# A change to a kernel

A Trainium2 kernel in raw Bass for eight cores. Each change is traced through the code before it is run; then its result is given, and at the end why.

## The inputs

From the reference program:

~~~python
kernel_name = 'mk_seq_postln_d1_jaxref_1024_2b0b7f'
~~~

The reference program's inputs, by name, type and shape, before any split over the cores:

~~~text
L0_attn_x: float32 [4, 4096, 1024]
L0_attn_W_in: float32 [1024, 3072]
L0_attn_b_in: float32 [3072]
L0_attn_k0: float32 [1, 1024, 128]
L0_attn_k1: float32 [1, 1024, 128]
L0_attn_gamma: float32 [1024]
L0_attn_beta: float32 [1024]
L0_attn_W_out: float32 [1024, 1024]
L0_attn_b_out: float32 [1024]
L0_ffn_norm1_w: float32 [1024]
L0_ffn_w1: float32 [4096, 1024]
L0_ffn_act_scale: float32 [1]
L0_ffn_act_bias: float32 [1]
L0_ffn_norm2_w: float32 [4096]
L0_ffn_w2: float32 [1024, 4096]
~~~

## The kernel

This version passes the check below. Parts that the changes do not touch are left out, as marked.

~~~python
import numpy as np
import ml_dtypes
import concourse.bass as bass
import concourse.mybir as mybir
from concourse.bass_utils import run_bass_kernel_spmd
F32 = mybir.dt.float32
BF16 = mybir.dt.bfloat16
F16 = mybir.dt.float16
OP = mybir.AluOpType
ACT = mybir.ActivationFunctionType
AX = mybir.AxisListType.X
BFnp = ml_dtypes.bfloat16
D = 1024
OPROJ = 3072
HID = 4096
KS = 128
TILE = 128
NHALO = 2
NT = 16
NALL = NHALO + NT
NW1T = HID // TILE
NW2T = D // TILE
NWELEM = float(HID * D)
_TAPS = ()
_LOCKSTEP = False
_TRIG_NAMES = ("wf1a", "wf1b", "wf2a", "wf2b", "winv1", "nwinv1", "winv2",
               "mc", "mi", "mb")
def _phase_pair(phase_int, sgn):
    P = np.mod(phase_int, 256).astype(np.int64)
    S = np.asarray(sgn, np.float64).copy()
    quarter = (P % 64 == 0)
    v0 = np.select([P == 0, P == 64, P == 128, P == 192], [0.0, 1.0, 0.0, -1.0])
    S = np.where(quarter, S * v0, S)
    P = np.where(quarter, 64, P)
    return P.astype(np.float32), S.astype(np.float32)
def _host_consts():
    N = 256
# ... lines 38 to 40 left out
    def put(name, phase, sgn):
        P, S = _phase_pair(phase, np.broadcast_to(np.asarray(sgn, np.float64),
                                                  P0.shape))
        c["P_" + name] = P
        c["SGN_" + name] = S
# ... lines 46 to 81 left out
_CONST_SPECS = (
# ... lines 83 to 89 left out
_TRIG_SBUF_DT = {"mc": F32, "mi": F32, "mb": F32}
_ENGS = ("tensor", "vector", "scalar", "gpsimd", "sync")
_DMA_LANES = {"DS": 12, "DQ": 6}
_SEMS = (("T", "V", "S", "Q")
         + tuple(f"DS{i}" for i in range(_DMA_LANES["DS"]))
         + tuple(f"DQ{i}" for i in range(_DMA_LANES["DQ"])))
_OWNER = {"T": "tensor", "V": "vector", "S": "scalar", "Q": "gpsimd"}
class Sch:
    def __init__(self):
        self.ops = {e: [] for e in _ENGS}
        self.cnt = {s: 0 for s in _SEMS}
        self.dma_rr = {"DS": 0, "DQ": 0}
    @staticmethod
    def _flat(deps):
        out = []
        def rec(d):
            if not d:
                return
            if isinstance(d, tuple) and len(d) == 2 and isinstance(d[0], str):
                out.append(d)
                return
            for x in d:
                rec(x)
        rec(tuple(deps))
        return tuple(out)
    def op(self, eng, fn, deps=(), inc=None, own=()):
        deps = self._flat(deps) + tuple(("=" + s, v) for s, v in self._flat(own))
        if _LOCKSTEP:
            deps = self.barrier()
            if inc is None:
                inc = {"tensor": "T", "vector": "V", "scalar": "S",
                       "gpsimd": "Q", "sync": None}[eng]
        tok = None
        if inc:
            if inc in _DMA_LANES:
                lane = self.dma_rr[inc]
                self.dma_rr[inc] = (lane + 1) % _DMA_LANES[inc]
                sem = f"{inc}{lane}"
                if self.cnt[sem] > 0:
                    deps = deps + ((sem, self.cnt[sem]),)
                self.cnt[sem] += 16
                tok = (sem, self.cnt[sem])
                self.ops[eng].append((fn, deps, sem))
                return tok
            self.cnt[inc] += 1
            tok = (inc, self.cnt[inc])
        self.ops[eng].append((fn, deps, inc))
        return tok
    def barrier(self):
        return tuple((s, v) for s, v in self.cnt.items() if v > 0)
    def replay(self, eng_name, e, sems):
        waited = {}
        for fn, deps, inc in self.ops[eng_name]:
            for s, v in deps:
                if s[0] == "=":
                    s = s[1:]
                elif _OWNER.get(s) == eng_name:
                    continue
                if waited.get(s, 0) < v:
                    e.wait_ge(sems[s], v)
                    waited[s] = v
            inst = fn(e)
            if inc:
                assert inst is not None
                if inc.startswith("D"):
                    inst.then_inc(sems[inc], 16)
                else:
                    e.maybe_drain_then_inc((sems[inc], 1), fusable=True)
class Arena:
    def __init__(self, nc):
        self.nc = nc
        self.base = (nc.sbuf_base + 31) // 32 * 32
        self.total = nc.sbuf_top - self.base
        self.cur = 0
        self.marks = []
    def alloc(self, name, shape, dtype):
        per_part = int(np.prod(shape[1:])) * mybir.dt.size(dtype)
        off = (self.cur + 31) // 32 * 32
        self.cur = off + per_part
        assert self.cur <= self.total, \
            f"SBUF arena overflow at {name}: {self.cur} > {self.total}"
        return self.nc.alloc_sbuf_tensor_at(name, shape, dtype,
                                            offset=self.base + off)
    def push(self):
        self.marks.append(self.cur)
    def pop(self):
        self.cur = self.marks.pop()
def build_nc():
    nc = bass.Bass("TRN2", target_bir_lowering=False)
    dram = {}
    def din(name, shape, dtype=F32):
        dram[name] = nc.dram_tensor(name, shape, dtype, kind="ExternalInput").ap()
        return dram[name]
    x_own = din("x_own", [NT * TILE, D])
    x_halo = din("x_halo", [NHALO * TILE, D])
    hm = din("hm", [128, NHALO])
    W_in = din("W_in", [D, OPROJ])
    b_in = din("b_in", [1, OPROJ])
    k0_t = din("k0_t", [D, KS])
    k1_t = din("k1_t", [D, KS])
    gamma_t = din("gamma_t", [128, 8])
    beta_t = din("beta_t", [128, 8])
    W_out = din("W_out", [D, D])
# ... lines 193 to 201 left out
    out_d = nc.dram_tensor("out", [NT * TILE, D], F32, kind="ExternalOutput").ap()
    taps_d = {}
    for tname, _bk, tshape, tdt in _TAPS:
        taps_d[tname] = nc.dram_tensor(tname, tshape, tdt, kind="ExternalOutput").ap()
    sc_xp = nc.dram_tensor("sc_xp", [NT * TILE, D], BF16, kind="Internal").ap()
    sc_wq1 = nc.dram_tensor("sc_wq1", [HID, D], BF16, kind="Internal").ap()
    sc_wq2 = nc.dram_tensor("sc_wq2", [D, HID], BF16, kind="Internal").ap()
    ar = Arena(nc)
    A = ar.alloc
    cst = {}
    for cn, cs, csd, _dd in _CONST_SPECS:
        if cn.startswith("P_") or cn.startswith("SGN_"):
            continue
        cst[cn] = A("s_" + cn, cs, csd)
    for tn in _TRIG_NAMES:
        cst[tn] = A("s_" + tn, [128, 128], _TRIG_SBUF_DT.get(tn, BF16))
    hm_s = A("hm_s", [128, NHALO], F32)
    epsc = A("epsc", [128, 2], F32)
# ... lines 220 to 225 left out
    wtot = A("wtot", [128, 2], F32)
    stat = {n: A("st_" + n, [128, 20], F32) for n in
            ("mu1", "m21", "rs1", "nmr1", "mu2", "m22", "rs2", "nmr2",
             "ssq", "amx1", "m1", "k1", "ss2", "amx2", "m2", "k2",
             "mu3", "m23", "rs3", "nmr3", "tmpa", "tmpb", "tmpc")}
    xp_t = [A(f"xp{i}", [128, D], BF16) for i in range(3)]
    out_t = A("outb", [128, D], F32)
    ar.push()
    Wg = A("Wg", [128, 8 * OPROJ], BF16)
    Wo = A("Wo", [128, 8 * D], BF16)
    Ktab = {k_: A("Ktab_" + k_, [128, D], BF16)
            for k_ in ("K0C", "K0I", "K0B", "K1C", "K1I", "K1B")}
    b_st = A("b_st", [1, OPROJ + D], BF16)
    b_eff = A("b_eff", [1, OPROJ], BF16)
    xr = [A(f"xr{i}", [128, D], F32) for i in range(4)]
    xn = [A(f"xn{i}", [128, D], BF16) for i in range(2)]
    xnT = [A(f"xnT{i}", [128, D], BF16) for i in range(2)]
    sq_sink = A("sq_sink", [128, D], F32)
    r_buf = A("r_buf", [128, D], F32)
    ar.push()
    wf32 = [A(f"wf32{i}", [128, OPROJ], F32) for i in range(2)]
    kT_b = A("kT_b", [128, D], F32)
    ar.pop()
    proj = [A(f"proj{i}", [128, OPROJ], BF16) for i in range(3)]
    y1 = [A(f"y1_{i}", [128, D], BF16) for i in range(3)]
    y2 = [A("y2_0", [128, D], BF16)]
    y2T = [A("y2T0", [128, D], BF16)]
    Pb = [A(f"Pb{i}", [128, 1024], BF16) for i in range(4)]
    a_peak = ar.cur
    ar.pop()
    ar.push()
    wqf = [A(f"wqf{i}", [128, HID], F32) for i in range(2)]
    wqb = [A(f"wqb{i}", [128, HID], BF16) for i in range(2)]
    wgt = A("wgt", [128, HID], BF16)
    totb = A("totb", [128, 1], F32)
    thrw = A("thrw", [128, 1], F32)
    nthrw = A("nthrw", [128, 1], F32)
    w_peak = ar.cur
    ar.pop()
    ar.push()
    wq1T = [A(f"wq1T{i}", [128, HID], BF16) for i in range(8)]
    wq2Tc = [A(f"wq2T{i}", [128, D], BF16) for i in range(32)]
    nw1r = A("nw1r", [128, D], BF16)
    nw2r = A("nw2r", [128, HID], BF16)
    t1 = A("t1", [128, D], F32)
    sqj = A("sqj", [128, 1024], BF16)
    xq1 = A("xq1", [128, D], BF16)
    xq1T = [A(f"xq1T{i}", [128, D], BF16) for i in range(2)]
    r1s = [A(f"r1s{i}", [128, 1024], F32) for i in range(2)]
    t2f = A("t2f", [128, HID], F32)
    q16 = [A(f"q16{i}", [128, 1024], F16) for i in range(2)]
    xq2o = [A(f"xq2o{i}", [128, 1024], BF16) for i in range(2)]
    xq2Tc = [A(f"xq2Tc{i}", [128, 1024], BF16) for i in range(3)]
    bnst = A("bnst", [128, 12], F32)
    mv3 = A("mv3", [128, 2 * NT], F32)
    ch = A("ch", [128, 8 * 2 * NT], F32)
    b_peak = ar.cur
    ar.pop()
    sch = Sch()
    psum_specs = [("ps_tr", [128, 1024], BF16), ("pj", [128, 1024], F32),
                  ("yc1", [128, 1024], F32), ("yc2", [128, 1024], F32),
                  ("ps_g", [128, 512], F32)]
    from contextlib import ExitStack
    ctx = ExitStack()
    ps = {n: ctx.enter_context(nc.psum_tensor(n, s, d)) for n, s, d in psum_specs}
    sems = {s: ctx.enter_context(nc.semaphore("sem_" + s)) for s in _SEMS}
    for _sn, _st in stat.items():
        sch.op("vector", (lambda st_: lambda e: e.memset(st_[:], 0.0))(_st), (), "V")
    tok_eps = sch.op("vector", lambda e: e.memset(epsc[:, 0:1], 1e-5), (), "V")
    tok_eps = sch.op("vector", lambda e: e.memset(epsc[:, 1:2], 1e-8), (tok_eps,), "V")
    free = {}
    tap_tok = {}
    def F(key):
        a, b = free.get(key), tap_tok.get(key)
        if b is None:
            return a
        return (a, b) if a is not None else b
    def pshalf(name, h):
        return ps[name][:, h * 512:(h + 1) * 512]
    def Fb(name):
        return (F(name + "0"), F(name + "1"))
    def setfree(name, tok):
        free[name + "0"] = tok
        free[name + "1"] = tok
    tok_cst = {}
    for cn, _s, csd, cdd in _CONST_SPECS:
        if cn.startswith("P_") or cn.startswith("SGN_"):
            continue
        if csd != cdd:
            tok_cst[cn] = sch.op("gpsimd", (lambda cn: lambda e: e.dma_start(
# ... lines 316 to 328 left out
    for _i, _funcs in enumerate(get_activation_tables(nc.m.arch).values()):
        fs = set(_funcs)
        if _sin_set is None and ACT.Sin in fs:
            _sin_set = _i
        if _main_set is None and {ACT.Identity, ACT.Square, ACT.Relu,
                                  ACT.Ln, ACT.Exp}.issubset(fs):
            _main_set = _i
        if _sqrt_set is None and {ACT.Identity, ACT.Square, ACT.Relu,
                                  ACT.Sqrt}.issubset(fs):
            _sqrt_set = _i
    assert _sin_set is not None and _main_set is not None
    assert _sqrt_set is not None
    sch.op("scalar", (lambda sid: lambda e: e.add_instruction(
        mybir.InstLoadActFuncSet(
# ... lines 343 to 345 left out
    def _tslices(b):
        o = b * 640
        return (stage[:, o:o + 128], stage[:, o + 128:o + 256],
                stage[:, o + 256:o + 384], stage[:, o + 384:o + 512],
                stage[:, o + 512:o + 640])
    prev_gen = None
    prev_bank = [None, None]
    for ti, tn in enumerate(_TRIG_NAMES):
# ... lines 354 to 359 left out
        tg1 = sch.op("vector", (lambda sA, sP: lambda e: e.tensor_scalar(
            sA, sP, _chi, None, OP.mult))(sA, sP), (tokP,), "V")
        tg2 = sch.op("vector", (lambda sB, sP, sA: lambda e: e.scalar_tensor_tensor(
            sB, sP, _clo, sA, OP.mult, OP.add))(sB, sP, sA), (tg1,), "V")
        tg3 = sch.op("vector", (lambda sA, sP: lambda e: e.tensor_scalar(
            sA, sP, 128.5, None, OP.is_gt))(sA, sP), (tg2,), "V")
        tg4 = sch.op("vector", (lambda sC, sA, sB: lambda e: e.scalar_tensor_tensor(
            sC, sA, -_thi, sB, OP.mult, OP.add))(sC, sA, sB), (tg3,), "V")
        tg5 = sch.op("vector", (lambda sB, sA, sC: lambda e: e.scalar_tensor_tensor(
            sB, sA, -_tlo, sC, OP.mult, OP.add))(sB, sA, sC), (tg4,), "V")
        tg6 = sch.op("scalar", (lambda sC, sB: lambda e: e.activation(
            sC, sB, ACT.Sin))(sC, sB), (tg5,), "S")
        prev_gen = sch.op("vector", (lambda tn, sC, sG: lambda e: e.tensor_tensor(
            cst[tn][:], sC, sG, OP.mult))(tn, sC, sG), (tg6, tokS), "V")
        prev_bank[b] = prev_gen
        tok_cst[tn] = prev_gen
# ... lines 376 to 384 left out
    tok_ab_mm = sch.op("tensor", lambda e: e.matmul(
        ps["ps_g"][:, 0:2], cst["ones_row_f32"][:], thr_row[0:1, 0:2],
        start=True, stop=True), (tok_bin, tok_abin, tok_cst["ones_row_f32"]), "T")
    tok_asab = sch.op("vector", lambda e: e.tensor_copy(asab[:], ps["ps_g"][:, 0:2]),
                      (tok_ab_mm,), "V")
    free["ps_g"] = tok_asab
    tok_binrow = sch.op("gpsimd", lambda e: e.dma_start(
        out=b_st[0:1, 0:OPROJ], in_=b_in), (), "DQ")
# ... lines 393 to 395 left out
    for ki, kd in ((0, k0_t), (1, k1_t)):
# ... lines 397 to 411 left out
        for tab, mat in (("C", "mc"), ("I", "mi"), ("B", "mb")):
            key = f"K{ki}{tab}"
            tmm = None
            for dc in range(2):
                tmm = sch.op("tensor", (lambda mat, dc: lambda e: e.matmul(
                    pshalf("pj", dc), cst[mat][:], kT_b[:, dc * 512:(dc + 1) * 512],
                    start=True, stop=True))(mat, dc),
                    (tok_kT, tok_cst[mat], F(f"pj{dc}")), "T" if dc == 1 else None)
            tev = sch.op("vector", (lambda key: lambda e: e.tensor_copy(
                Ktab[key][:], ps["pj"][:]))(key), (tmm,), "V")
            setfree("pj", tev)
        tok_k[ki] = tev
    bias_banks = [("pj", 0), ("pj", 1), ("yc1", 0), ("yc1", 1),
                  ("yc2", 0), ("yc2", 1)]
    gamma_s = stat["tmpa"]
    beta_s = stat["tmpb"]
    tok_gl = sch.op("sync", lambda e: e.dma_start(out=gamma_s[:, 0:8], in_=gamma_t), (), "DS")
    tok_bl = sch.op("sync", lambda e: e.dma_start(out=beta_s[:, 0:8], in_=beta_t), (), "DS")
# ... lines 430 to 432 left out
    for c in range(8):
# ... lines 434 to 437 left out
        tok_wg_ev[c] = sch.op("vector", (lambda c, buf: lambda e: e.tensor_scalar(
            Wg[:, c * OPROJ:(c + 1) * OPROJ], wf32[buf][:],
            gamma_s[:, c:c + 1], None, OP.mult))(c, buf), (tok_wdma, tok_gl), "V")
        for oc in range(6):
            bn, bh = bias_banks[oc]
            tok_bias_mm[oc] = sch.op("tensor", (lambda c, buf, oc, bn, bh: lambda e:
                e.matmul(pshalf(bn, bh)[0:1, :], beta_s[:, c:c + 1],
                         wf32[buf][:, oc * 512:(oc + 1) * 512],
                         start=(c == 0), stop=(c == 7)))(c, buf, oc, bn, bh),
                (tok_wdma, tok_bl, F(f"{bn}{bh}") if c == 0 else None),
                "T" if oc == 5 else None)
        prev_wdma[buf] = (tok_wg_ev[c], tok_bias_mm[5])
    tok_beff = {}
    for oc in range(6):
        bn, bh = bias_banks[oc]
        tok_beff[oc] = sch.op("vector", (lambda oc, bn, bh: lambda e: e.tensor_tensor(
            b_eff[0:1, oc * 512:(oc + 1) * 512], pshalf(bn, bh)[0:1, :],
            b_st[0:1, oc * 512:(oc + 1) * 512], OP.add))(oc, bn, bh),
            (tok_bias_mm[5], tok_binrow), "V")
        free[f"{bn}{bh}"] = tok_beff[oc]
    tok_beff_all = tok_beff[5]
    tok_wo_all = []
    for c in range(8):
        tok_wo_all.append(sch.op("gpsimd", (lambda c: lambda e: e.dma_start(
            out=Wo[:, c * D:(c + 1) * D], in_=W_out[c * 128:(c + 1) * 128, :]))(c),
            (), "DQ"))
    tok_wo_all = tuple(tok_wo_all)
    conv_cst = tuple(tok_cst[n] for n in
                     ("wf1a", "wf1b", "wf2a", "wf2b", "winv1", "nwinv1", "winv2"))
    def emit_ln_stats(j, srcbuf, pre, eps, deps):
        mu, m2m, rs_, nmr = (stat["mu" + pre], stat["m2" + pre],
                             stat["rs" + pre], stat["nmr" + pre])
        tmu = sch.op("vector", (lambda: lambda e: e.reduce_sum(
            mu[:, j:j + 1], srcbuf[:], axis=AX))(), deps, "V")
        tm2 = sch.op("scalar", (lambda: lambda e: e.activation(
            sq_sink[:, 0:srcbuf.shape[-1]] if False else sq_sink[:],
            srcbuf[:], ACT.Square, accum_out=m2m[:, j:j + 1]))(), deps, "S")
        tmua = sch.op("scalar", (lambda: lambda e: e.activation(
            mu[:, j:j + 1], mu[:, j:j + 1], ACT.Identity, scale=1.0 / D))(), (tmu,), "S")
        tm2a = sch.op("scalar", (lambda: lambda e: e.activation(
            m2m[:, j:j + 1], m2m[:, j:j + 1], ACT.Identity, scale=1.0 / D,
            bias=epsc[:, 0:1]))(), (tm2, tok_eps), "S")
        tmu2 = sch.op("scalar", (lambda: lambda e: e.activation(
            stat["tmpc"][:, j:j + 1], mu[:, j:j + 1], ACT.Square))(), (tmua,), "S")
        tvar = sch.op("vector", (lambda: lambda e: e.tensor_tensor(
            m2m[:, j:j + 1], m2m[:, j:j + 1], stat["tmpc"][:, j:j + 1], OP.subtract))(),
            (tm2a, tmu2), "V")
        trr = sch.op("scalar", (lambda: lambda e: e.activation(
            rs_[:, j:j + 1], m2m[:, j:j + 1], ACT.Ln))(), (tvar,), "S")
        trs = sch.op("scalar", (lambda: lambda e: e.activation(
            rs_[:, j:j + 1], rs_[:, j:j + 1], ACT.Exp, scale=-0.5))(), (trr,), "S")
        tnmr = sch.op("vector", (lambda: lambda e: e.scalar_tensor_tensor(
            nmr[:, j:j + 1], mu[:, j:j + 1], -1.0, rs_[:, j:j + 1],
            OP.mult, OP.mult))(), (trs, tmua), "V")
        return trs, tnmr
    tok_x = [None] * NALL
    tok_xn = [None] * NALL
    tok_proj = [None] * NALL
    tok_y1 = [None] * NALL
    tok_y2 = [None] * NALL
    tok_r = [None] * NALL
    tok_xp_dma = [None] * NALL
    def tap(name, key_buf, deps, freekey=None):
        if not _TAPS:
            return
        for tname, bk, _s, _d in _TAPS:
            if bk == name:
                tk = sch.op("sync", (lambda tname, key_buf: lambda e: e.dma_start(
                    out=taps_d[tname], in_=key_buf[:]))(tname, key_buf), deps, "DS")
                if freekey:
                    p = tap_tok.get(freekey)
                    tap_tok[freekey] = tk if p is None else (p, tk)
    _PROJ_BANKS = ("pj", "yc1", "yc2")
    def emit_xload(j):
        xslot = j % 4
        src = x_halo[j * TILE:(j + 1) * TILE, :] if j < NHALO else \
            x_own[(j - NHALO) * TILE:(j - NHALO + 1) * TILE, :]
        tok_x[j] = sch.op("gpsimd", (lambda src, xslot: lambda e: e.dma_start(
            out=xr[xslot][:], in_=src))(src, xslot), (F(f"xr{xslot}"),), "DQ")
    def emit_ln1(j):
        xslot = j % 4
        trs, tnmr = emit_ln_stats(j, xr[xslot], "1", 1e-5, (tok_x[j],))
        xnb = j % 2
        tok_xn[j] = sch.op("scalar", (lambda j, xslot, xnb: lambda e: e.activation(
            xn[xnb][:], xr[xslot][:], ACT.Identity,
            bias=stat["nmr1"][:, j:j + 1], scale=stat["rs1"][:, j:j + 1]))(j, xslot, xnb),
            (trs, tnmr, F(f"xn{xnb}")), "S")
        if j < NHALO:
            free[f"xr{xslot}"] = tok_xn[j]
    def emit_front(j):
# ... lines 528 to 545 left out
        for p in range(3):
            bankT = _PROJ_BANKS[p]
            for h in range(2):
# ... lines 549 to 557 left out
                tmm = sch.op("tensor", (lambda oc, h, bankT: lambda e: e.matmul(
                    pshalf(bankT, h), cst["ones_row_bf"][:],
                    b_eff[0:1, oc * 512:oc * 512 + 512],
                    start=False, stop=True))(oc, h, bankT),
                    (tok_beff_all if j == 0 and p == 0 else None,),
                    "T" if h == 1 else None)
            if j < NHALO and p == 0:
                tev = sch.op("vector", (lambda j, p, pslot, bankT: lambda e:
                    e.tensor_scalar(proj[pslot][:, p * 1024:(p + 1) * 1024],
                                    ps[bankT][:], hm_s[:, j:j + 1], None,
                                    OP.mult))(j, p, pslot, bankT),
                    (tmm, tok_hm, F(f"proj{pslot}")), "V")
            else:
                tev = sch.op("vector", (lambda p, pslot, bankT: lambda e:
                    e.tensor_copy(proj[pslot][:, p * 1024:(p + 1) * 1024],
                                  ps[bankT][:]))(p, pslot, bankT),
                    (tmm, F(f"proj{pslot}")), "V")
            setfree(bankT, tev)
            ev_last = tev
        tok_proj[j] = ev_last
        free[f"xnT{xnb}"] = tmm
    def conv_hop(jj, src_bufs, src_toks, gate_buf, gate_off, gate_tok,
                 Kpre, dst_buf, dst_free_key, extra=()):
        tf1 = tf2 = None
        for dc in range(2):
            tf1 = sch.op("tensor", (lambda dc: lambda e: e.matmul(
                pshalf("yc1", dc), cst["wf1a"][:],
                src_bufs[0][:, dc * 512:(dc + 1) * 512],
                start=True, stop=False))(dc),
                (src_toks[0], F(f"yc1{dc}")) + (extra if dc == 0 else ()), None)
            tf1 = sch.op("tensor", (lambda dc: lambda e: e.matmul(
                pshalf("yc1", dc), cst["wf1b"][:],
                src_bufs[1][:, dc * 512:(dc + 1) * 512],
                start=False, stop=True))(dc), (src_toks[1],),
                "T" if dc == 1 else None)
        for dc in range(2):
            tf2 = sch.op("tensor", (lambda dc: lambda e: e.matmul(
                pshalf("yc2", dc), cst["wf2a"][:],
                src_bufs[0][:, dc * 512:(dc + 1) * 512],
                start=True, stop=False))(dc), (F(f"yc2{dc}"),), None)
            tf2 = sch.op("tensor", (lambda dc: lambda e: e.matmul(
                pshalf("yc2", dc), cst["wf2b"][:],
                src_bufs[1][:, dc * 512:(dc + 1) * 512],
                start=False, stop=True))(dc), (),
                "T" if dc == 1 else None)
        tp = []
        for pi, (bank, tabk) in enumerate(
# ... lines 605 to 607 left out
            tp.append(sch.op("vector", (lambda pi, bank, tabk: lambda e:
                e.tensor_tensor(Pb[pi][:], ps[bank][:], Ktab[tabk][:],
                                OP.mult))(pi, bank, tabk),
                (tdep, F(f"Pb{pi}")), "V"))
        setfree("yc1", tp[1])
# ... lines 613 to 625 left out
        tg = sch.op("vector", (lambda gate_off: lambda e: e.tensor_tensor(
            dst_buf[:], ps["pj"][:],
            gate_buf[:, gate_off:gate_off + 1024], OP.mult))(gate_off),
            (tiv, gate_tok, F(dst_free_key)), "V")
        setfree("pj", tg)
        return tg
    def emit_conv1(j):
        pprev, pcur = (j - 1) % 3, j % 3
        y1slot = j % 3
        tok_y1[j] = conv_hop(
            j, (proj[pprev], proj[pcur]), (tok_proj[j - 1], tok_proj[j]),
            proj[pcur], D, tok_proj[j], "K0", y1[y1slot], f"y1_{y1slot}",
            extra=conv_cst if j == 1 else ())
    def emit_conv2_wout(j):
# ... lines 640 to 644 left out
        free[f"y1_{(j - 1) % 3}"] = tok_y2[j]
        free[f"proj{pcur}"] = (free.get(f"proj{pcur}"), tok_y2[j])
        ttr2 = None
        for c in range(8):
# ... lines 649 to 659 left out
        for oc in range(2):
# ... lines 661 to 668 left out
            tmm2 = sch.op("tensor", (lambda oc: lambda e: e.matmul(
                pshalf("pj", oc), cst["ones_row_bf"][:],
                b_st[0:1, OPROJ + oc * 512:OPROJ + oc * 512 + 512],
                start=False, stop=True))(oc),
                (tok_boutrow if j == 2 and oc == 0 else None,),
                "T" if oc == 1 else None)
        ev_r = sch.op("vector", (lambda xslot: lambda e:
            e.scalar_tensor_tensor(r_buf[:], xr[xslot][:], 2.0,
                                   ps["pj"][:], OP.mult, OP.add))(xslot),
            (tmm2, tok_x[j], F("r_buf")), "V")
        setfree("pj", ev_r)
# ... lines 680 to 682 left out
        trs2, tnmr2 = emit_ln_stats(j, r_buf, "2", 1e-5, (tok_r[j],))
        xpb = j % 2
        tok_xp = sch.op("scalar", (lambda j, xpb: lambda e: e.activation(
            xp_t[xpb][:], r_buf[:], ACT.Identity,
            bias=stat["nmr2"][:, j:j + 1], scale=stat["rs2"][:, j:j + 1]))(j, xpb),
            (trs2, tnmr2, F(f"xp{xpb}")), "S")
        free["r_buf"] = tok_xp
        tok_xp_dma[j] = sch.op("gpsimd", (lambda j, xpb: lambda e: e.dma_start(
            out=sc_xp[(j - NHALO) * TILE:(j - NHALO + 1) * TILE, :],
            in_=xp_t[xpb][:]))(j, xpb), (tok_xp,), "DQ")
        free[f"xp{xpb}"] = tok_xp_dma[j]
    emit_xload(0)
    emit_ln1(0)
# ... lines 696 to 708 left out
    def wquant(wdram, ntiles, width, wsum, scdram, mc_t, wtcol):
        toks_sum = []
        prev = [F("wqf0"), F("wqf1")]
        for i in range(ntiles):
# ... lines 713 to 716 left out
            ts_ = sch.op("vector", (lambda i, buf: lambda e: e.reduce_sum(
                wsum[:, i:i + 1], wqf[buf][:, 0:width], axis=AX,
                apply_absolute_value=True))(i, buf), (td,), "V")
            prev[buf] = ts_
            toks_sum.append(ts_)
# ... lines 722 to 726 left out
        tmm = sch.op("tensor", (lambda: lambda e: e.matmul(
            ps["ps_g"][:, 0:1], cst["ones_sq_f32"][:], wtot[:, wtcol:wtcol + 1],
            start=True, stop=True))(), (trow, F("ps_g"), tok_cst["ones_sq_f32"]), "T")
        tev = sch.op("vector", (lambda: lambda e: e.tensor_copy(
            totb[:], ps["ps_g"][:, 0:1]))(), (tmm, F("totb")), "V")
        free["ps_g"] = tev
        tap(f"totb_{wtcol}", totb, (tev,), freekey="totb")
        tmc = sch.op("vector", (lambda: lambda e: e.tensor_scalar(
            mc_t[:], totb[:], 1.0 / NWELEM, 1e-5, OP.mult, OP.max))(), (tev,), "V")
        free["totb"] = tmc
        tth = sch.op("vector", (lambda: lambda e: e.tensor_scalar(
            thrw[:], mc_t[:], 0.5, None, OP.mult))(), (tmc, F("thrw")), "V")
        tnt = sch.op("vector", (lambda: lambda e: e.tensor_scalar(
            nthrw[:], thrw[:], -1.0, None, OP.mult))(), (tth, F("nthrw")), "V")
        prev_d = [None, None]
        tlast = None
        tstores = []
        for i in range(ntiles):
# ... lines 745 to 748 left out
            tg_ = sch.op("vector", (lambda i, buf: lambda e: e.tensor_scalar(
                wgt[:, 0:width], wqf[buf][:, 0:width], nthrw[:], None,
                OP.is_lt))(i, buf), (td, tnt, F("wgt")), "V")
            tq_ = sch.op("vector", (lambda i, buf: lambda e: e.scalar_tensor_tensor(
                wqb[buf][:, 0:width], wqf[buf][:, 0:width], thrw[:],
                wgt[:, 0:width], OP.is_gt, OP.subtract))(i, buf),
                (tg_, F(f"wqb{buf}")), "V")
            free["wgt"] = tq_
# ... lines 757 to 774 left out
    for dc in range(8):
        tok_wq1T[dc] = sch.op("sync", (lambda dc: lambda e: e.dma_start(
            out=wq1T[dc][:], in_=sc_wq1[:, dc * 128:(dc + 1) * 128],
            transpose=True))(dc), barrierW + tok_wq1, "DS")
    for dc in range(8):
        tap(f"wq1T{dc}", wq1T[dc], (tok_wq1T[dc],))
    tok_wq2T = [None] * 32
    for hc in range(32):
        tok_wq2T[hc] = sch.op("sync", (lambda hc: lambda e: e.dma_start(
            out=wq2Tc[hc][:], in_=sc_wq2[:, hc * 128:(hc + 1) * 128],
            transpose=True))(hc), barrierW + tok_wq2, "DS")
    tok_nw1row = sch.op("sync", lambda e: e.dma_start(
        out=t1[0:1, 0:D], in_=nw1_r), barrierW, "DS")
    tok_nw2row = sch.op("sync", lambda e: e.dma_start(
        out=t2f[0:1, 0:HID], in_=nw2_r), barrierW, "DS")
    tok_nwb = {}
    for oc in range(2):
        tm = sch.op("tensor", (lambda oc: lambda e: e.matmul(
            ps["ps_g"][:], cst["ones_row_f32"][:], t1[0:1, oc * 512:(oc + 1) * 512],
            start=True, stop=True))(oc), barrierW + (tok_nw1row, F("ps_g")), "T")
        tok_nwb[oc] = sch.op("vector", (lambda oc: lambda e: e.tensor_copy(
            nw1r[:, oc * 512:(oc + 1) * 512], ps["ps_g"][:]))(oc), (tm,), "V")
# ... lines 797 to 799 left out
    for oc in range(8):
        tm = sch.op("tensor", (lambda oc: lambda e: e.matmul(
            ps["ps_g"][:], cst["ones_row_f32"][:], t2f[0:1, oc * 512:(oc + 1) * 512],
            start=True, stop=True))(oc), (tok_nw2row, F("ps_g")), "T")
        tok_nwb[oc] = sch.op("vector", (lambda oc: lambda e: e.tensor_copy(
            nw2r[:, oc * 512:(oc + 1) * 512], ps["ps_g"][:]))(oc), (tm,), "V")
        free["ps_g"] = tok_nwb[oc]
    tok_nw2r = tok_nwb[7]
    free["t1"] = tok_nw1r_T
    for _k in range(4):
        free[f"t2f{_k}"] = tm
    sch.op("scalar", (lambda sid: lambda e: e.add_instruction(
        mybir.InstLoadActFuncSet(
            name=nc.get_next_instruction_name(), act_func_set_id=sid,
            ins=[], outs=[])))(_sqrt_set), barrierW, None)
    def ch_col(t, pre, i):
        o = (t * 2 + pre) * 8 + i
        return ch[:, o:o + 1]
    def quantise(dst, src, m_col, q16b, m_tok, src_tok, q16_key, dst_key):
        ta = sch.op("vector", lambda e: e.tensor_scalar(
            q16b[:], src, m_col, 1536.0, OP.mult, OP.add),
            (src_tok, F(q16_key)), "V", own=(m_tok,))
        tb = sch.op("vector", lambda e: e.tensor_scalar(
            dst[:], q16b[:], -1536.0, None, OP.add), (ta, F(dst_key)), "V")
        free[q16_key] = tb
        return ta, tb
    def scale_chain(t, pre, ss_col, amax_col, n, mc_col, ss_tok, amax_tok):
        std, rs, c, ic = (ch_col(t, pre, i) for i in range(4))
        m, k = ch_col(t, pre, 4), ch_col(t, pre, 5)
        t_std = sch.op("scalar", lambda e: e.activation(
            std, ss_col, ACT.Sqrt, scale=1.0 / n, bias=epsc[:, 1:2]),
            (ss_tok, tok_eps), "S", own=(ss_tok,))
        t_rs = sch.op("vector", lambda e: e.reciprocal(rs, std), (t_std,), "V")
        t_c = sch.op("vector", lambda e: e.tensor_scalar(
            c, amax_col, rs, 1e-5, OP.mult, OP.max), (amax_tok,), "V", own=(t_rs, amax_tok))
        t_ic = sch.op("vector", lambda e: e.reciprocal(ic, c), (), "V", own=(t_c,))
        t_m = sch.op("vector", lambda e: e.tensor_scalar(
            m, ic, rs, 127.0, OP.mult, OP.mult), (), "V", own=(t_ic,))
        t_k = sch.op("vector", lambda e: e.tensor_scalar(
            k, c, mc_col, 1.0 / 127.0, OP.mult, OP.mult), (), "V")
        return m, k, t_m, t_k
    tok_out_dma = []
    S1 = {}
    S2 = {}
    n16 = [0]
    def emit_xp_load(t):
        xpb = t % 3
        S1[t] = {"ld": sch.op("sync", lambda e: e.dma_start(
            out=xp_t[xpb][:], in_=sc_xp[t * TILE:(t + 1) * TILE, :]),
            (F(f"xp{xpb}"), tok_xp_dma[t + NHALO]) + (barrierW if t < 3 else ()), "DS")}
    def emit_quant1(t):
        xpb = t % 3
        d = S1[t]
        tss = sch.op("scalar", lambda e: e.activation(
            sqj[:], xp_t[xpb][:], ACT.Square, accum_out=stat["ssq"][:, t:t + 1]),
            (d["ld"],), "S")
        tt1 = sch.op("vector", lambda e: e.tensor_tensor(
            t1[:], xp_t[xpb][:], nw1r[:], OP.mult), (d["ld"], tok_nw1r, F("t1")), "V")
        tam = sch.op("vector", lambda e: e.reduce_max(
            stat["amx1"][:, t:t + 1], t1[:], axis=AX, apply_absolute_value=True), (tt1,), "V")
        m, k, t_m, t_k = scale_chain(t, 0, stat["ssq"][:, t:t + 1], stat["amx1"][:, t:t + 1],
                                     D, mc1b[:], tss, tam)
        h = n16[0] % 2
        n16[0] += 1
        ta, tq = quantise(xq1, t1[:], m, q16[h], t_m, tt1, f"q16{h}", "xq1")
        free["t1"] = ta
        b = t % 2
        d["xT"] = sch.op("sync", lambda e: e.dma_start(
            out=xq1T[b][:].rearrange("p (j r) -> p j r", j=8), in_=xq1[:], transpose=True),
            (tq, F(f"xq1T{b}")), "DS")
        free["xq1"] = d["xT"]
        d["k"], d["tk"] = k, t_k
    def emit_up(t, c):
        bank = ("pj", "yc2")[c % 2]
        b = t % 2
        tmm = None
        for h in range(2):
            for dc in range(8):
                tmm = sch.op("tensor", (lambda dc, h: lambda e: e.matmul(
                    pshalf(bank, h), xq1T[b][:, dc * 128:(dc + 1) * 128],
                    wq1T[dc][:, c * 1024 + h * 512:c * 1024 + (h + 1) * 512],
                    start=(dc == 0), stop=(dc == 7)))(dc, h),
                    (S1[t]["xT"], F(f"{bank}{h}") if dc == 0 else None,
                     tok_wq1T[dc] if t == 0 else None),
                    "T" if dc == 7 else None)
        if c == 3:
            free[f"xq1T{b}"] = tmm
        rb = c % 2
        trel = sch.op("scalar", lambda e: e.activation(
            r1s[rb][:], ps[bank][:], ACT.Relu, scale=S1[t]["k"]),
            (tmm, S1[t]["tk"]), "S")
        setfree(bank, trel)
        sch.op("scalar", lambda e: e.activation(r1s[rb][:], r1s[rb][:], ACT.Square), (), "S")
        seg = t2f[:, c * 1024:(c + 1) * 1024]
        ta = sch.op("scalar", lambda e: e.activation(
            seg, r1s[rb][:], ACT.Identity, scale=asab[:, 0:1], bias=asab[:, 1:2]),
            (tok_asab if t == 0 else None, F(f"t2f{c}")), "S")
        tss = sch.op("scalar", lambda e: e.activation(
            sqj[:], seg, ACT.Square, accum_out=stat["ss2"][:, 16 + c:17 + c]), (F("ss2"),), "S")
        tt = sch.op("vector", lambda e: e.tensor_tensor(
            seg, seg, nw2r[:, c * 1024:(c + 1) * 1024], OP.mult),
            (tss, tok_nw2r if t == 0 else None), "V")
        tam = sch.op("vector", lambda e: e.reduce_max(
            stat["amx2"][:, 16 + c:17 + c], seg, axis=AX, apply_absolute_value=True), (tt,), "V")
        S2.setdefault(t, {"ss": [], "t": [], "am": []})
        S2[t]["ss"].append(tss)
        S2[t]["t"].append(tt)
        S2[t]["am"].append(tam)
    def emit_quant2(t):
        d = S2[t]
        ss, am = stat["ss2"][:, t:t + 1], stat["amx2"][:, t:t + 1]
        tssc = sch.op("vector", lambda e: e.reduce_sum(ss, stat["ss2"][:, 16:20], axis=AX),
                      tuple(d["ss"]), "V")
        free["ss2"] = tssc
        tamc = sch.op("vector", lambda e: e.reduce_max(am, stat["amx2"][:, 16:20], axis=AX),
                      (), "V", own=(d["am"][3],))
        m, k, t_m, t_k = scale_chain(t, 1, ss, am, HID, mc2b[:], tssc, tamc)
        d["k"], d["tk"], d["m"], d["tm"], d["xT"] = k, t_k, m, t_m, []
    def emit_round2(t, chunks):
        d = S2[t]
        for c in chunks:
            h = n16[0] % 2
            n16[0] += 1
            ta, tq = quantise(xq2o[c % 2], t2f[:, c * 1024:(c + 1) * 1024], d["m"], q16[h],
                              d["tm"], d["t"][c], f"q16{h}", f"xq2o{c % 2}")
            free[f"t2f{c}"] = ta
            tx = sch.op("sync", (lambda c: lambda e: e.dma_start(
                out=xq2Tc[c % 3][:].rearrange("p (j r) -> p j r", j=8), in_=xq2o[c % 2][:],
                transpose=True))(c), (tq, F(f"xq2Tc{c % 3}")), "DS")
            free[f"xq2o{c % 2}"] = tx
            d["xT"].append(tx)
    def emit_down(t, c):
        tmm = None
        for oc in range(2):
            for q in range(8):
                tmm = sch.op("tensor", (lambda q, oc: lambda e: e.matmul(
                    pshalf("yc1", oc), xq2Tc[c % 3][:, q * 128:(q + 1) * 128],
                    wq2Tc[c * 8 + q][:, oc * 512:(oc + 1) * 512],
                    start=(c == 0 and q == 0), stop=(c == 3 and q == 7),
                    skip_group_check=True))(q, oc),
                    (S2[t]["xT"][c],
                     tok_wq2T[c * 8 + q] if t == 0 and oc == 0 else None,
                     F(f"yc1{oc}") if (c == 0 and q == 0) else None),
                    "T" if (oc == 1 and q == 7) else None)
        free[f"xq2Tc{c % 3}"] = tmm
        S2[t]["mm"] = tmm
    def emit_sum(t):
        xpb = t % 3
        tev = sch.op("vector", lambda e: e.scalar_tensor_tensor(
            out_t[:], ps["yc1"][:], S2[t]["k"], xp_t[xpb][:], OP.mult, OP.add),
            (S2[t]["mm"], F("outb")), "V", own=(S2[t]["tk"],))
        setfree("yc1", tev)
        free[f"xp{xpb}"] = tev
        for h in range(2):
            tbn = sch.op("vector", (lambda h: lambda e: e.bn_stats(
                bnst[:, h * 6:(h + 1) * 6], out_t[:, h * 512:(h + 1) * 512]))(h), (), "V")
        mu, var = mv3[:, 2 * t:2 * t + 1], mv3[:, 2 * t + 1:2 * t + 2]
        tag = sch.op("vector", lambda e: e.bn_aggr(mv3[:, 2 * t:2 * t + 2], bnst[:]),
                     (), "V", own=(tbn,))
        S2[t]["mv"] = (mu, var, tag)
    def emit_norm(t):
        mu, var, tag = S2[t]["mv"]
        std, rs, nmr = (stat[n][:, t:t + 1] for n in ("m23", "rs3", "nmr3"))
        tsd = sch.op("scalar", lambda e: e.activation(
            std, var, ACT.Sqrt, bias=epsc[:, 0:1]), (tag, tok_eps), "S")
        trs = sch.op("vector", lambda e: e.reciprocal(rs, std), (tsd,), "V")
        tnm = sch.op("vector", lambda e: e.scalar_tensor_tensor(
            nmr, mu, -1.0, rs, OP.mult, OP.mult), (), "V", own=(trs,))
        tout = sch.op("scalar", lambda e: e.activation(
            out_t[:], out_t[:], ACT.Identity, bias=nmr, scale=rs), (tnm,), "S")
        tdma = sch.op("sync", lambda e: e.dma_start(
            out=out_d[t * TILE:(t + 1) * TILE, :], in_=out_t[:]), (tout,), "DS")
        free["outb"] = tdma
        tok_out_dma.append(tdma)
    emit_xp_load(0)
    emit_quant1(0)
    for s in range(NT + 2):
        t, p, o = s, s - 1, s - 2
        if 0 <= p < NT:
            emit_quant2(p)
            emit_round2(p, (0, 1, 2))
        if 0 <= o < NT:
            emit_sum(o)
        if t + 1 < NT:
            emit_xp_load(t + 1)
        if t < NT:
            emit_up(t, 0)
            emit_up(t, 1)
        if 0 <= o < NT:
            emit_norm(o)
        if 0 <= p < NT:
# ... lines 991 to 1004 left out
    with nc.Block() as block:
        @block.sync
        def _(e):
            sch.replay("sync", e, sems)
            for s, v in final:
                e.wait_ge(sems[s], v)
        @block.tensor
        def _(e):
            sch.replay("tensor", e, sems)
        @block.vector
        def _(e):
            sch.replay("vector", e, sems)
        @block.scalar
        def _(e):
            sch.replay("scalar", e, sems)
        @block.gpsimd
        def _(e):
            sch.replay("gpsimd", e, sems)
    ctx.close()
    return nc
_cache = {}
def kernel(L0_attn_x, L0_attn_W_in, L0_attn_b_in, L0_attn_k0, L0_attn_k1,
# ... lines 1027 to 1030 left out
    B, T, _ = x.shape
# ... lines 1032 to 1058 left out
    for core in range(8):
# ... lines 1060 to 1072 left out
    for core in range(8):
# ... lines 1074 to 1078 left out
~~~

## The check

Each version is built for the chip and then run in the instruction-level simulator with its race detector on. The run must end, and the outputs must be finite and agree with the reference within bounds. A version can fail by a data race, a semaphore race, a deadlock, NaN or inf, wrong values, a read of memory that it has not written, or a refusal by the build. The simulator fills memory that was never written with NaN and refuses most reads of bytes that still belong to an earlier tile. The race detector takes semaphore waits and drains, with what follows from them, as order. Queue order serves between TensorE's matmuls and transposes, except in the row-tile case below; on another engine it does not order a compute instruction's write after an earlier compute instruction's read, whatever the distance. It also counts as data races, when nothing orders them, two engines on one PSUM bank and 32-partition quadrant, reads included; two matmuls from different row tiles of one tiling mode into one bank and quadrant; and two Pool instructions in which different Q7 cores both read or both write the same 16 partitions, the cores being counted from each operand's start partition. A wait on an engine's compute instruction covers its earlier compute instructions. Most reads of SBUF or PSUM bytes last written under another tensor's name are refused, padding included.

## Change 1, to the kernel above

~~~diff
--- before.py
+++ after.py
@@ -140,21 +140,20 @@
     def replay(self, eng_name, e, sems):
         waited = {}
         for fn, deps, inc in self.ops[eng_name]:
+            need = {}
             for s, v in deps:
-                if s[0] == "=":
-                    s = s[1:]
-                elif _OWNER.get(s) == eng_name:
-                    continue
+                s = s.lstrip("=")
                 if waited.get(s, 0) < v:
-                    e.wait_ge(sems[s], v)
                     waited[s] = v
+                    need[s] = v
+            need = list(need.items())
+            for s, v in need[:-1]:
+                e.wait_ge(sems[s], v)
             inst = fn(e)
+            if need:
+                inst.wait_op(sems[need[-1][0]], need[-1][1], "sem-ge")
             if inc:
-                assert inst is not None
-                if inc.startswith("D"):
-                    inst.then_inc(sems[inc], 16)
-                else:
-                    e.maybe_drain_then_inc((sems[inc], 1), fusable=True)
+                inst.then_inc(sems[inc], 16 if inc.startswith("D") else 1)
 class Arena:
     def __init__(self, nc):
         self.nc = nc
~~~

### Trace

1. The diff has one hunk, in `Sch.replay`, so it alters every instruction of all five queues.
   - (a) The `_OWNER.get(s) == eng_name` skip goes. Same-engine tokens named in `deps` are now waited on, as those named in `own` already were.
   - (b) All waits but the last stay as `e.wait_ge`. The last is attached with `inst.wait_op(..., "sem-ge")`.
   - (c) `e.maybe_drain_then_inc((sems[inc], 1), fusable=True)` goes. Compute increments become `inst.then_inc(sems[inc], 1)`; DMA increments stay at 16.
   - (d) The `assert inst is not None` goes.
   - No buffer, bank, shape or index changes.

2. Place (a): can a queue wait on its own later increment? `op` returns `(inc, self.cnt[inc])` after counting, and a dep can only name a token that already exists. The first two `epsc` memsets show the values: 23 stat memsets take V to 23, the first `epsc` memset makes 24, and the second has dep ("V", 24) and makes 25. It now waits on V >= 24, which earlier vector instructions supply. A middle case is `t_rs` with dep `t_std` on S, again an earlier token. The last out DMA waits on `tout`, already emitted. Every wait points backwards in emission order, so no cycle forms.

3. Place (a), the `need` dictionary: can a larger wait be lost? For deps (V, 5), (V, 9), `waited` goes to 5 and then 9, and `need["V"]` is overwritten with 9. For (V, 9), (V, 5) the second is not taken. The larger value survives either way. `s.lstrip("=")` turns "=V" into "V" and leaves "DS3" alone.

4. Place (b): does moving the last wait onto the instruction lose it for later ones? `waited[s] = v` lets later instructions of that queue omit it. An attached wait holds its instruction at the head of the engine; the Trainium skill's PSUM page calls the ScalarE, VectorE and GpSimdE queues strict FIFO, so later ones there start after it. On TensorE the matmuls start in program order. For `InstLoadActFuncSet` with `barrierW`, `fn(e)` must return an object with `wait_op`; what `add_instruction` returns is not printed, so nothing rests on it.

5. Place (c), semaphore counts: each compute op with an inc still adds exactly 1, and each DMA adds 16, with the lane's earlier count still put in `deps`. Totals agree with `cnt`. One queue alone increments each of T, V and S. The counts therefore close.

6. Place (c), order within one engine: what did the removed call give? It could drain the engine before the increment, which orders the following instruction after the earlier one without any token. The replacement puts the increment on the instruction itself and leaves no drain in replay. The order that remains on vector and scalar is only what `deps` and `own` name. The Trainium skill's VectorE page says the pipeline flush after an op does not make a same-engine read-after-write safe without a semaphore, and mentions stale tails of a tile. So each same-engine pair with no named token has to be tested.

7. The LN chain of `emit_ln_stats`: is a token missing? `tmua` names `tmu`, `tm2a` names `tm2`, `tmu2` names `tmua`, `tvar` names `tm2a` and `tmu2`, `trr` names `tvar`, `trs` names `trr`, `tnmr` names `trs`. All were skipped before when same-engine, and all are now real waits. `sq_sink` is rewritten by the next tile's Square, but `tm2a` has waited on the former Square's S token. This chain closes through its named deps.

8. `scale_chain` and `quantise`: `t_c` has own `t_rs`, `t_ic` has own `t_c`, `t_m` has own `t_ic`. `t_k` has empty deps and reads `c`, but `t_ic` ahead of it on vector already waited on `t_c`. `ta` has own `m_tok`, and `tb` names `ta`, now waited. These close.

9. `emit_up(0, 0)`, scalar queue, with `rb` = 0:
   - `trel`: Relu writes `r1s[0]` [128, 1024] from `ps["pj"]`, increments S to some n.
   - `e.activation(r1s[rb][:], r1s[rb][:], ACT.Square), (), "S"`: reads and rewrites `r1s[0]`. Its `deps` are `()` and `own` is `()`, so `need` is empty and it carries no wait.
   - `ta`: reads `r1s[0]`, waits on `tok_asab` (V) at t = 0 and `F("t2f0")` (T from the nw2 broadcast). Neither is S.
   - `tss`: reads `seg` written by `ta`; its only dep is `F("ss2")`, `None` on this first trip.

   Does any wait reach back to S = n before the Square reads? The Square follows Relu immediately on the same queue, with no instruction between them that waits. No other engine's token is taken there, so nothing transitive helps. With the drain gone, the write of `r1s[0]` by Relu and the read by Square are unordered, and the same holds for Square to `ta` and `ta` to `tss`.

10. Does a later trip differ? At t = 8, c = 3, `rb` = 1: Relu, then Square with empty deps, then `ta` with `F("t2f3")`, a V token from `emit_round2` of an earlier tile, which precedes the new Relu. The same gap appears on every chunk, all 64 of them; t = 15 has it too.

11. Remaining places, briefly. `emit_sum`: `tev` writes `out_t` on vector and `bn_stats` h = 0 reads `out_t[:, 0:512]` with deps `()`, no wait between them; the h = 1 call is the same. `bn_aggr` has own `tbn`, which covers `bnst`. `emit_quant2`: `tamc` names `d["am"][3]` and a wait on an instruction covers earlier ones, so it closes. `emit_norm`: `tnm` has own `trs`, and `tout` waits on `tnm`.

12. TensorE: do matmuls with `None` increments need the drain? Queue order serves between the TensorE instructions here, whose stationary operands all start at partition 0, and readers wait on the last matmul's T token, so accumulation into `pj`, `yc1` and `yc2` stays ordered. Lines inside `conv_hop` and `emit_front` are partly left out and are not used.

13. Weighing: waits, counts and TensorE order hold. The Relu to Square read-after-write on `r1s` in `emit_up` has neither semaphore nor drain on any schedule, and `bn_stats` after `tev` repeats the kind on vector. The forecast is that the race detector reports unordered accesses in SBUF; wrong values could only follow from that, and no deadlock stands before it.

Verdict before the run: it fails with a data race (chance of passing: 5 in 100).

### Result

The version failed with a data race.

~~~text
RaceCondition: Single-core race (core 0)
READ(r1s0_185) without proper synchronization with prior op WRITE(r1s0_185) which is Activation instruction #251, but this READ is only synchronized with Activation instructions through #250.
Prior Instruction I-6699 : ACT Activation wait:S[sem_V]>=626 out=[dt.float32@r1s0_185_set:[[1024, 128], [1, 1024]]] in=[dt.float32@pj_set:[[1024, 128], [1, 1024]], 0, dt.float32@ch_197_set+5:[[256, 128], [1, 1]], 0] func=ActivationFunctionType.Relu  update:S[sem_S]++1
Current Instruction I-6700 : ACT Activation out=[dt.float32@r1s0_185_set:[[1024, 128], [1, 1024]]] in=[dt.float32@r1s0_185_set:[[1024, 128], [1, 1024]], 0, 1, 0] func=ActivationFunctionType.Square  update:S[sem_S]++1
~~~

## Trying a fix

Step 9 found it: I-6699 is `trel`, Activation #251, writing `r1s0_185`; I-6700 is the `ACT.Square` with empty deps, ordered only through #250. The removed `maybe_drain_then_inc` supplied that order. Step 11's `bn_stats` gap and rewrites of `sqj` by `emit_quant1` need tokens too.

~~~diff
--- before.py
+++ after.py
@@ -852,5 +852,6 @@
         tss = sch.op("scalar", lambda e: e.activation(
             sqj[:], xp_t[xpb][:], ACT.Square, accum_out=stat["ssq"][:, t:t + 1]),
-            (d["ld"],), "S")
+            (d["ld"], F("sqj")), "S")
+        free["sqj"] = tss
         tt1 = sch.op("vector", lambda e: e.tensor_tensor(
             t1[:], xp_t[xpb][:], nw1r[:], OP.mult), (d["ld"], tok_nw1r, F("t1")), "V")
@@ -889,11 +890,14 @@
             (tmm, S1[t]["tk"]), "S")
         setfree(bank, trel)
-        sch.op("scalar", lambda e: e.activation(r1s[rb][:], r1s[rb][:], ACT.Square), (), "S")
+        tsq = sch.op("scalar", lambda e: e.activation(
+            r1s[rb][:], r1s[rb][:], ACT.Square), (), "S", own=(trel,))
         seg = t2f[:, c * 1024:(c + 1) * 1024]
         ta = sch.op("scalar", lambda e: e.activation(
             seg, r1s[rb][:], ACT.Identity, scale=asab[:, 0:1], bias=asab[:, 1:2]),
-            (tok_asab if t == 0 else None, F(f"t2f{c}")), "S")
+            (tok_asab if t == 0 else None, F(f"t2f{c}")), "S", own=(tsq,))
         tss = sch.op("scalar", lambda e: e.activation(
-            sqj[:], seg, ACT.Square, accum_out=stat["ss2"][:, 16 + c:17 + c]), (F("ss2"),), "S")
+            sqj[:], seg, ACT.Square, accum_out=stat["ss2"][:, 16 + c:17 + c]),
+            (F("ss2"),), "S", own=(ta,))
+        free["sqj"] = tss
         tt = sch.op("vector", lambda e: e.tensor_tensor(
             seg, seg, nw2r[:, c * 1024:(c + 1) * 1024], OP.mult),
@@ -952,5 +956,6 @@
         for h in range(2):
             tbn = sch.op("vector", (lambda h: lambda e: e.bn_stats(
-                bnst[:, h * 6:(h + 1) * 6], out_t[:, h * 512:(h + 1) * 512]))(h), (), "V")
+                bnst[:, h * 6:(h + 1) * 6], out_t[:, h * 512:(h + 1) * 512]))(h),
+                (), "V", own=(tev,))
         mu, var = mv3[:, 2 * t:2 * t + 1], mv3[:, 2 * t + 1:2 * t + 2]
         tag = sch.op("vector", lambda e: e.bn_aggr(mv3[:, 2 * t:2 * t + 2], bnst[:]),
~~~

Relu, Square, `ta` and `tss` now wait in turn on S. The next chunk's Square also covers the earlier `sqj` write, and `F("sqj")` covers the one in `emit_quant1`. Both `bn_stats` follow `tev`. Every new token exists already and points backwards, so counts and space stay equal and no cycle forms. The remaining risk is another undeclared pair after I-6700, possibly in a left-out line; the printed chains of that phase appear closed. Chance of passing: 88 in 100.

The patched version passed the check.

The run confirms that the tokens close the reported pair and that none elsewhere was missing for the check; the version was not run on a chip. The patch cures the fault: it adds waits and takes nothing of change 1 back. The forecast's "Relu, Square, `ta` and `tss` now wait in turn on S" is false for Relu: `trel` names `(tmm, S1[t]["tk"])`, no S token. The `sqj` and `bn_stats` hunks were not tested alone.

## Why change 1 failed

The rule comes from the check as the message applies it: on ScalarE, queue order alone does not order a read after an earlier write; a wait or a drain has to. Before the change `e.maybe_drain_then_inc((sems[inc], 1), fusable=True)` protected the empty `deps`: on the evidence a drain came with the increment, although its body is not printed.

Harm on a chip is unclear and not run. The Trainium skill's VectorE page reports measured stale reads without a semaphore, including a ScalarE accumulator output used as the next op's `scale`. That is not a full-tile Relu followed by a Square that rereads the tile from its start. The ScalarE page gives an overlap of about 93 ns between back-to-back ACTIVATEs.

The trace in hindsight. Step 9 decided it, after step 6 saw that the drain goes: it names the exact pair in the message and the empty `deps`. Its finding holds, but one detail is false: `ta` issues no wait on `tok_asab` or `F("t2f0")`, because Relu just before it has already waited on later V and T tokens and `waited` drops both.

Step 1 says too much with "every instruction of all five queues": a DMA without waits, such as the first constant load, of `ident_bf`, is emitted as before.

Recounted: 23 stat memsets (8 + 8 + 7), so the `epsc` tokens are 24 and 25; 16 tiles of 4 chunks give 64.

Step 6 rests on what `maybe_drain_then_inc` does, which is not printed; the result fits it. The message comes from a running program, so the doubt in step 4 about building the `InstLoadActFuncSet` wait is settled.

The gap of `bn_stats` after `tev` in step 11 was not reached by the failing run; the patched version orders it with `own=(tev,)`. The trace did not name the successive `sqj` writes in `emit_up` and `emit_quant1`, which the patched version also orders.

To carry over. When a change replaces a drain-and-increment with a bare increment, look on every compute queue except TensorE's for instructions, neighbouring or further apart, that share a buffer, with at least one of them writing it, and that carry no token for each other, and check that some wait or drain covers each pair; on TensorE's, check the same for two matmuls from different row tiles of one tiling mode into one bank and quadrant.
